# A change to a kernel

A Trainium2 kernel in raw Bass. Each change is traced through the code before it is run; then its result is given, and at the end why.

## The inputs

From the reference program:

~~~python
kernel_name = 'mk_hybrid_d1_jaxref_r4_5c62de'
~~~

The reference program's inputs, by name, type and shape:

~~~text
L0_attn_a_x: float32 [4, 512, 512]
L0_attn_a_gamma: float32 [512]
L0_attn_a_beta: float32 [512]
L0_attn_a_W1: float32 [128, 512]
L0_attn_a_b1: float32 [128]
L0_attn_a_W2: float32 [64, 128]
L0_attn_a_b2: float32 [64]
L0_attn_a_W3: float32 [1, 64]
L0_attn_a_b3: float32 [1]
L0_attn_a_Wqkv: float32 [192, 512]
L0_attn_a_bqkv: float32 [192]
L0_attn_a_Wout: float32 [512, 64]
L0_attn_a_bout: float32 [512]
L0_attn_b_W_attn: float32 [512, 1536]
L0_attn_b_W_proj: float32 [512, 512]
L0_attn_b_lambda_q1: float32 [512]
L0_attn_b_lambda_k1: float32 [512]
L0_attn_b_lambda_q2: float32 [512]
L0_attn_b_lambda_k2: float32 [512]
L0_ffn_w_gate_up: float32 [4096, 512]
L0_ffn_w_down: float32 [512, 2048]
~~~

## The kernel

This version passes the check below. Parts that the changes do not touch are left out, as marked.

~~~python
from collections import Counter
from contextlib import ExitStack
import concourse.bass as bass
from concourse import mybir
ALU = mybir.AluOpType
ACT = mybir.ActivationFunctionType
AX = mybir.AxisListType
F32 = mybir.dt.float32
F32R = mybir.dt.float32r
BF16 = mybir.dt.bfloat16
F16 = mybir.dt.float16
P = 128
B, S, D = 4, 512, 512
NT = S // P
ND = D // P
# ... lines 16 to 18 left out
HB, HDB = 16, 16
INTER = 2048
NI = INTER // P
# ... lines 22 to 33 left out
    def wait_ge(self, sem, value):
        if value > self.seen.get(sem.name, 0):
            self.engine.wait_ge(sem, value)
            self.seen[sem.name] = value
class Chain:
    def __init__(self, queue, sem):
        self.queue, self.sem, self.count = queue, sem, 0
# ... lines 41 to 57 left out
        k.pool, k.sp = Queue(nc.gpsimd), Queue(nc.sync)
        queues = (k.pe, k.dve, k.act, k.pool, k.sp)
        def signal(name):
            return ctx.enter_context(nc.semaphore(name))
        def sb(mem, name, shape, dt=F32):
            return mem.enter_context(nc.sbuf_tensor(name, shape, dt))
        k.flag, k.sb = signal, sb
# ... lines 65 to 86 left out
        for queue in queues:
# ... lines 88 to 102 left out
        for queue in queues:
            queue.wait_ge(a.x_added, B * NT)
        x_added = feed_forward(k, "ffn1", None)
        load_root(k)
        for queue in queues:
            queue.wait_ge(x_added, NT * UNITS_F)
        x_added = attention_b(k)
        load_root(k)
        for queue in queues:
# ... lines 112 to 133 left out
CHUNK = 16
# ... lines 135 to 148 left out
    order = [step for part in FIRST for step in (("project", 0, part), ("split_w2",))[:1 + (part == "turn1")]]
    order.append(("act_row", 0, 1))
    rounds, behind = [], []
# ... lines 152 to 175 left out
    order = [("own_keys", n) for n in range(KEYS_AHEAD)] + [("values", 0)] + [("turn", 0, t) for t in range(NT)]
    side, weighted, places = [], [], []
# ... lines 178 to 185 left out
    def place():
        while places and ("scores", places[0][1], CHUNK - 1, 1) not in order[-3:]:
            order.append(places.pop(0))
# ... lines 189 to 222 left out
    steps = []
# ... lines 224 to 233 left out
    sb, signal = k.sb, k.flag
# ... lines 235 to 245 left out
    a.x_added = signal("x_added_a")
# ... lines 247 to 249 left out
    sb, signal = k.sb, k.flag
# ... lines 251 to 294 left out
    p.ln_var_made, p.ln_sd_made, p.x_shift_made, p.y_made, p.z_made, p.x_plus_y = (
        signal(n) for n in ("ln_var_made", "ln_sd_made", "x_shift_made", "y_made", "z_made", "x_plus_y"))
    p.z_turned, p.xn_made, p.h_done, p.words_made, p.row_bias_made = (
        signal(n) for n in ("z_turned", "xn_made", "h_done", "words_made", "row_bias_made"))
    p.largest_made, p.largest_turned, p.largest_spread, p.scale_made, p.parts_made = (
        signal(n) for n in ("largest_made", "largest_turned", "largest_spread", "scale_made", "parts_made"))
# ... lines 301 to 303 left out
        signal(n) for n in ("qk_done", "qk_hi_made", "qk_split", "v_done", "v_made"))
    p.act_row_made, p.w2_split = signal("act_row_made"), signal("w2_split")
    p.pair_in_made, p.pair_out, p.mid_made, p.mid_read = (
        signal(n) for n in ("pair_in_made", "pair_out", "mid_made", "mid_read"))
# ... lines 308 to 313 left out
def pairs(k, p, a):
    nc, d, ps, x = k.nc, k.d, k.ps, k.x
    pe, dve, act, pool, sp, chain = k.pe, k.dve, k.act, k.pool, k.sp, k.dve_chain
# ... lines 317 to 352 left out
        queue = nc.scalar if t % 2 else nc.sync
# ... lines 354 to 581 left out
    def scalar(kind, *at):
# ... lines 583 to 637 left out
        elif kind == "pair":
            tile, r = at
            act.wait_ge(p.small, p.small_all)
            for g in range(2):
                n = 32 * tile + 2 * r + g
                bank = 2 * (n % 2)
# ... lines 644 to 692 left out
def attention_a(k, p, a, mem, nth):
    nc, ps, x = k.nc, k.ps, k.x
    pe, dve, act, pool, sp, chain = k.pe, k.dve, k.act, k.pool, k.sp, k.dve_chain
    sb, signal = k.sb, k.flag
    N_EX, N_KEYS = 16, 28
    EXP_BANKS, OUT_BANK, SIDE_BANK = (4, 5), 6, 7
# ... lines 699 to 713 left out
        signal(n) for n in ("edges_made", "own_keys_made", "v_aug_made", "mask_turned", "mask_t_made"))
    scores_done, maxes_made, maxes_turned, max_t_made = (
        signal(n) for n in ("scores_done", "maxes_made", "maxes_turned", "max_t_made"))
    exp_in, ex_made, weighted_done, ao_t_made = (
        signal(n) for n in ("exp_in", "ex_made", "weighted_done", "ao_t_made"))
    sums_turned, ao_made, ao_turned, feat_made, out_done = (
        signal(n) for n in ("sums_turned", "ao_made", "ao_turned", "feat_made", "out_done"))
# ... lines 721 to 723 left out
    for step in nth:
        if step[0] not in ("turn", "place", "divide", "feature", "project_a"):
            continue
        bank = SIDE_BANK
        if step[0] in ("divide", "feature", "project_a") and step[1] == B - 1:
            bank, users = (SIDE_BANK, *EXP_BANKS)[users % 3], users + 1
        side_bank[step], side_before[step] = bank, last.get(bank)
        last[bank] = step
    def side_free(step):
        before = side_before[step]
# ... lines 734 to 783 left out
    def tensor(kind, *at):
        step = (kind, *at)
        if kind == "turn":
            b, t = at
            side_free(step)
            bank = ps[:, SIDE_BANK, 0:S // 2].bitcast(BF16)
# ... lines 790 to 881 left out
    def vector(kind, *at):
# ... lines 883 to 889 left out
        elif kind == "divide":
            b, t = at
            sums = ps[:, side_bank[step], 0:2 * P].rearrange("p (u c r) -> p u c r", u=2, r=32)
# ... lines 893 to 902 left out
        elif kind == "project_a":
            b, t = at
            dve.wait_ge(out_done, nth[step])
            nc.vector.tensor_tensor(x[:, NT * b + t, :], x[:, NT * b + t, :], ps[:, side_bank[step], :],
                                    ALU.add).then_inc(a.x_added, 1)
            dve.wait_ge(a.x_added, nth[step])
            x_statistics(k, NT * b + t)
    def scalar(kind, *at):
        step = (kind, *at)
        if kind == "turn":
# ... lines 913 to 915 left out
            nc.scalar.activation(mask_t[:, b % 2, t, :], ps[:, SIDE_BANK, 0:S // 2].bitcast(BF16),
                                 ACT.Copy).then_inc(mask_t_made, 1)
# ... lines 918 to 938 left out
        elif kind == "weighted" and at[1:] == (1, GROUPS - 1, 1):
# ... lines 940 to 943 left out
            nc.scalar.activation(ao_t[:, c % 3, :], ps[:, OUT_BANK, :], ACT.Copy).then_inc(ao_t_made, 1)
        elif kind == "feature":
            b, t = at
            act.wait_ge(ao_turned, nth[step])
            nc.scalar.activation(ao_feat[0:KA, t % 2, :], ps[0:KA, side_bank[step], 0:P],
                                 ACT.Copy).then_inc(feat_made, 1)
    def gpsimd(kind, *at):
# ... lines 951 to 959 left out
        elif kind == "own_keys":
# ... lines 961 to 966 left out
            if n >= N_KEYS:
                before, h_before = divmod(n - N_KEYS, CHUNK)
                pool.wait_ge(exp_in, nth_exp(before, 1, h_before, 1) + 1)
            nc.gpsimd.tensor_scalar(own_keys(n), a.ks[:, c // 2, c % 2, :], a.own_step[:, h:h + 1], None,
                                    ALU.mult).then_inc(own_keys_made, 1)
            own_keys_so_far[0] = n + 1
    own_keys_so_far = [0]
    def v_aug_so_far(n):
        before = list(nth)[:list(nth).index(("own_keys", n))]
        return 4 * sum(step[0] == "values" for step in before)
    def sync(kind, *at):
        if kind == "place":
            c, = at
            sp.wait_ge(max_t_made, c + 1)
            sp.wait_ge(scores_done, 2 * CHUNK * (c + 1))
# ... lines 982 to 986 left out
        values = values.rearrange("p w t h e -> p (w t) h e")
    return values.rearrange("p t (u g c) e -> p (t u) g c e", u=2, c=4)[:, :, g]
OC = 2
CHUNKS = NI // OC
PAIRS = B // 2
# ... lines 992 to 999 stand in the diff
    def wait_ge(self, sem, value):
# ... lines 1001 to 1038 stand in the diff
    pe, dve, act, pool, sp = (Since(queue, k.ffn_before) for queue in (k.pe, k.dve, k.act, k.pool, k.sp))
    WU = ND * 2 * OC * P
    out_dram = d["out"].rearrange("b (t p) n -> b p t n", p=P)
    def signal(part):
# ... lines 1043 to 1049 stand in the diff
    difference_made, operand_hi, lo_by_dve, lo_by_pool = (
# ... lines 1051 to 1058 stand in the diff
        signal(n) for n in ("inner_high_made", "inner_low_made", "in_hi_made", "in_made", "down_done"))
    with ExitStack() as mem:
        raw_up = k.sb(mem, name + "_raw_up", [P, 2, ND, 2, P])
        raw_down = k.sb(mem, name + "_raw_down", [P, 2, D])
        sums = k.sb(mem, name + "_sums", [P, 4, 2, P])
        a_hi = k.sb(mem, name + "_a_hi", [P, 2, 7, 2, P], F32R)
        a_lo = k.sb(mem, name + "_a_lo", [P, 2, 7, 2, P], F32R)
        d_hi = k.sb(mem, name + "_d_hi", [P, 2, OC, D], F32R)
        d_lo = k.sb(mem, name + "_d_lo", [P, 2, OC, D], F32R)
        z = k.sb(mem, name + "_z", [P, NT, D])
# ... lines 1069 to 1100 stand in the diff
                queue.wait_ge(lo_by_dve, len(of_dve) * p + of_dve.index(n) + 1)
        def wait_for_turned(queue, b, halves):
# ... lines 1103 to 1116 stand in the diff
                b, f = at
                pe.wait_ge(z_made, b + 1)
                if b:
                    pe.wait_ge(by_dve if f % 2 else by_act, 2 * b + f // 2 if b > 1 else f // 2 + 1)
                for t in range(NT):
                    i = nc.tensor.transpose(ps[:, turn_bank(b, f), t * P:t * P + P], z[:, t, f * P:f * P + P],
                                            k.ident[:, :])
# ... lines 1124 to 1169 stand in the diff
                    pe.wait_ge(by_dve if t % 2 else by_act, 2 * B)
                n = 0
                for i_part, w_part in ((in_hi, d_hi), (in_lo, d_hi), (in_hi, d_lo)):
                    for o in range(OC):
                        i = nc.tensor.matmul(ps[:, bank, :], i_part[:, b, o, t * P:t * P + P], w_part[:, w, o, :],
                                             start=n == 0, stop=n == 3 * OC - 1)
                        n += 1
                i.then_inc(down_done, 1)
        def vector(kind, *at):
            if kind == "norm":
                b, = at
                dve.wait_ge(z_turned, ND * b)
                if b == 2:
                    operands_made(dve, 0)
                for t in range(NT):
                    n = NT * b + t
                    i = nc.vector.tensor_scalar(z[:, t, :], x[:, n, :], k.x_mv[:, n, 0:1], k.x_rs[:, n:n + 1],
                                                ALU.subtract, ALU.mult)
                i.then_inc(z_made, 1)
            elif kind == "turned" and at[1] % 2:
                b, f = at
                dve.wait_ge(z_turned, ND * b + f + 1)
                if b > 1:
                    operands_made(dve, 0)
                nc.vector.tensor_copy(z_t[:, b % 2, f, :], ps[:, turn_bank(b, f), :]).then_inc(by_dve, 1)
            elif kind == "difference":
                p, n = at
                if n == 1:
                    dve.wait_ge(z_turned, 2 * ND * (p + 1))
                    wait_for_turned(dve, 2 * p + 1, 1)
                    i = nc.vector.tensor_tensor(t_1, b_12, b_11, ALU.subtract)
                elif n == 2:
                    wait_for_turned(dve, 2 * p + 1, 2)
# ... lines 1203 to 1208 stand in the diff
                    wait_for_low(dve, p, 5)
                    dve.wait_ge(difference_made, 4 * p + 2)
                    i = nc.vector.tensor_tensor(t_4, b_21, t_2, ALU.subtract)
                i.then_inc(difference_made, 1)
# ... lines 1213 to 1261 stand in the diff
                nc.vector.tensor_tensor(x[:, n, :], x[:, n, :], ps[:, 6 + t % 2, :], ALU.add).then_inc(x_added, 1)
                if c % CHUNKS == CHUNKS - 1 and not stored:
                    dve.wait_ge(x_added, v + 1)
                    x_statistics(k, n)
        def scalar(kind, *at):
            if kind == "split":
# ... lines 1268 to 1281 stand in the diff
            elif kind == "turned" and at[1] % 2 == 0:
                b, f = at
                act.wait_ge(z_turned, ND * b + f + 1)
                if b > 1:
                    operands_made(act, 0)
                nc.scalar.activation(z_t[:, b % 2, f, :], ps[:, turn_bank(b, f), :], ACT.Copy).then_inc(by_act, 1)
            elif kind == "operand":
                p, n = at
# ... lines 1290 to 1318 stand in the diff
                act.wait_ge(inner_high_made if b else inner_low_made, s + 1)
                act.wait_ge(down_done, 2 * NT * (s // 2))
                nc.scalar.activation(in_hi[:, b, s % 2, :], inner[:, :], ACT.Copy).then_inc(in_hi_made, 1)
        def gpsimd(kind, *at):
            if kind == "sums":
# ... lines 1324 to 1342 stand in the diff
                pool.wait_ge(down_hi_made, s + 1)
                nc.gpsimd.tensor_tensor(d_lo[:, s // 2 % 2, s % 2, :], raw_down[:, s % 2, :],
                                        d_hi[:, s // 2 % 2, s % 2, :].bitcast(F32),
                                        ALU.subtract).then_inc(down_lo_made, 1)
# ... lines 1347 to 1386 stand in the diff
HU = 4
UNITS_B = HB // HU
UNITS = B * UNITS_B
TILES, LAG = HU * NT, 6
def order_of_attention_b():
    order, side, light, divisions, due, half_done = [], [], [], [], [], []
# ... lines 1393 to 1395 left out
    def divide(n, piece):
        order.append(("divide_b", n, piece))
        if n % UNITS_B == UNITS_B - 1 and piece % 2:
            side.append(("project_b", n // UNITS_B, piece // 2))
    def advance():
        if half_done:
            step = half_done.pop()
            order.append((*step, 1))
            if step[0] == "project_b":
                light.append(("stats_b", step[1], step[2]))
            return
        step = side.pop(0)
        if step[0] in ("values_b", "product_b", "project_b"):
            order.append((*step, 0))
            half_done.append(step)
            return
        order.append(step)
# ... lines 1413 to 1439 left out
    side, due = due[:NT // 2], due[NT // 2:]
# ... lines 1441 to 1443 left out
    rows, own, sums = iter(()), iter(()), iter(())
    query_key = []
    for m in range(TILES * (UNITS + 1) + LAG + HU + 4):
# ... lines 1447 to 1463 left out
        if i == (LAG + HU) % TILES and 1 <= n <= UNITS:
            sums = iter([("weighted_b", n - 1, t) for t in range(NT)])
# ... lines 1466 to 1490 left out
def attention_b(k):
    nc, d, ps, x = k.nc, k.d, k.ps, k.x
    pe, dve, act, pool, sp, chain = k.pe, k.dve, k.act, k.pool, k.sp, k.dve_chain
    signal = k.flag
    ROWS, N_EX, SCALE = 97, 10, HDB ** -0.5
    O1_BANKS, O2_BANKS, SUM_BANK, SIDE = (0, 1, 2), (3, 4), 5, (6, 7)
    LAST_BANKS = O1_BANKS + O2_BANKS[:1]
    order = order_of_attention_b()
    nth = numbered(order)
    small, qk_weights, v_weights, proj_weights = (
        signal(n) for n in ("small_b", "weights_b_qk", "weights_b_v", "weights_b_proj"))
    ones_made, zb_made, zb_turned, zt_made, vb_done, vb_made = (
        signal(n) for n in ("ones_made", "zb_made", "zb_turned", "zt_made", "vb_done", "vb_made"))
    qk_done, hi_made, lo_made, max_in, max_made, maxes_turned, max_t_made = (
        signal(n) for n in ("qkb_done", "hi_made", "lo_made", "max_in", "max_made", "maxes_turned_b", "max_t_made_b"))
    exp_in, ex_made, ex_added, ex_added_last, weighted_done, out_sums, sums_done, sums_made = (
        signal(n) for n in ("exp_in_b", "ex_made_b", "ex_added", "ex_added_last", "weighted_done_b", "out_sums",
                            "sums_done", "sums_made"))
    divided, proj_done, x_added, lam_made, lam_exp, lam_spread, q_scale_made = (
        signal(n) for n in ("divided", "proj_done", "x_added_b", "lam_made", "lam_exp", "lam_spread", "q_scale_made"))
# ... lines 1511 to 1515 left out
    for step in order:
        if step[0] in ("turn_b", "place_b", "sums_b") or (
                step[0] in ("values_b", "product_b", "project_b") and step[3] == 0):
            bank = SIDE[len(side_bank) % 2]
# ... lines 1520 to 1523 left out
    def side_free(key):
        before = side_before[key]
# ... lines 1526 to 1539 left out
    with ExitStack() as mem:
        sb = k.sb
# ... lines 1542 to 1589 left out
        def add_exponentials(queue, engine, done, n, t, g, heads, before):
# ... lines 1591 to 1598 left out
            first = ex[:, tile_at(n, 0, g) % N_EX, :] if t == 1 else ex_sum[:, g, :]
            engine.tensor_tensor(ex_sum[:, g, :], first, ex[:, i % N_EX, :], ALU.add).then_inc(done, 1)
        def tensor(kind, *at):
# ... lines 1602 to 1610 left out
            elif kind == "values_b":
                b, t, half = at
                bank = side_bank[step[:3]]
# ... lines 1614 to 1622 left out
            elif kind == "product_b":
                n, i, half = at
                b, c, bank = n // UNITS_B, n % UNITS_B, side_bank[step[:3]]
# ... lines 1626 to 1662 left out
            elif kind == "weighted_b":
# ... lines 1664 to 1668 left out
                for g in range(HU):
                    i, first = tile_at(n, t, g), P * c + 32 * g
# ... lines 1671 to 1686 left out
            elif kind == "project_b":
                b, t, half = at
                bank = side_bank[step[:3]]
# ... lines 1690 to 1870 left out
    one = np.eye(16, dtype=np.float32)
    a["own_head"] = np.concatenate([np.repeat(one, 2, axis=0)] * (HALVES // 2) + [one])
    oc, chunks = 2, NI // 2
    up = of("ffn_w_gate_up").reshape(2, chunks, oc, P, ND, P).transpose(1, 5, 4, 0, 2, 3).reshape(chunks, P, -1)
    down = of("ffn_w_down").T.reshape(chunks, oc, P, D).transpose(0, 2, 1, 3).reshape(chunks, P, -1)
# ... lines 1876 to 1884 left out
    second = (np.arange(P) // HDB % 2).astype(np.float32)
# ... lines 1886 to 1898 left out
~~~

## The check

Each version is built for the chip and then run in the instruction-level simulator with its race detector on. The run must end, and the outputs must be finite and agree with the reference within bounds. A version can fail by a data race, a semaphore race, a deadlock, NaN or inf, wrong values, a read of memory that it has not written, or a refusal by the build. The simulator fills memory that was never written with NaN and refuses most reads of bytes that still belong to an earlier tile.

## Change 1, to the kernel above

~~~diff
--- before.py
+++ after.py
@@ -992,8 +992,14 @@
 UNITS_F = PAIRS * NI
 A_PLACE = {1: 0, 2: 1, 4: 2, 5: 3, 6: 4, 7: 5, 3: 6}
 PRODUCTS = (1, 6, 5, 2, 7, 3, 4)
-FIRST_PRODUCTS = (1, 2, 5, 3, 6, 7, 4)
-LOW_BY_POOL = (3, 4)
+OPERANDS = (1, 2, 3, 8, 6, 5, 7, 4)
+LOW_BY_POOL = (3, 7)
+def plain(s):
+    return s % NI == 0
+def plain_to(s):
+    return s // NI + 1
+def products_of(s):
+    return (11, 21, 12, 22) if plain(s) else PRODUCTS
 class Since:
     def __init__(self, queue, before):
         self.queue, self.before = queue, before
@@ -1001,38 +1007,43 @@
         if value > 0:
             self.queue.wait_ge(sem, value + self.before.get(sem.name, 0))
 def order_of_feed_forward():
-    order = [("load", 0), ("load", 1), ("split", 0, 0), ("norm", 0)] + [("turned", 0, f) for f in range(ND)]
-    order += [("norm", 1), ("operand", 0, 1), ("operand", 0, 2)] + [("turned", 1, f) for f in range(ND)]
-    order += [("product", 0, 1), ("first_copy", 0), ("sums", 0), ("difference", 0, 1), ("operand", 0, 5),
-              ("split", 0, 1), ("split", 0, 2), ("product", 0, 2), ("gate_low", 0), ("operand", 0, 3),
-              ("difference", 0, 2), ("operand", 0, 6), ("product", 0, 5), ("fifth_copy", 0), ("difference", 0, 3),
-              ("operand", 0, 7), ("product", 0, 3), ("difference", 0, 4), ("operand", 0, 4), ("product", 0, 6),
-              ("second_sum", 0), ("sums", 1), ("split", 1, 0), ("split", 1, 1), ("product", 0, 7), ("third_sum", 0),
-              ("up_high", 0), ("gate_high", 0), ("split", 1, 2), ("split_down", 0), ("load", 2), ("inner_high", 0),
-              ("low_high", 0), ("product", 0, 4), ("up_low", 0), ("inner_low", 0), ("low_low", 0), ("norm", 2)]
+    def split(s):
+        return [("split", s, part) for part in ((0, 1) if plain(s) else (2, 0, 1))] if s < UNITS_F else []
+    def load_up(s):
+        return [("load_up", s)] if s < UNITS_F else []
+    def behind(s):
+        steps = [("split_down", s)] + [("load_down", s + 2)] * (s + 2 < UNITS_F)
+        return steps + [("sums", s + 2)] * (s + 2 < UNITS_F and not plain(s + 2))
+    order = [("load_up", 0), ("load_down", 0), ("load_up", 1), ("load_down", 1)] + split(0) + load_up(2)
+    order += [("norm", 0)] + [("turned", 0, f) for f in range(ND)] + [("norm", 1), ("sums", 1)]
+    order += [("operand", 0, 1), ("operand", 0, 2)] + [("turned", 1, f) for f in range(ND)]
+    order += [("product", 0, 11), ("product", 0, 21), ("operand", 0, 3), ("operand", 0, 8), ("product", 0, 12),
+              ("product", 0, 22), ("difference", 0, 1), ("difference", 0, 2), ("operand", 0, 6), ("operand", 0, 5)]
+    order += split(1) + load_up(3) + [("gate_low", 0), ("difference", 0, 3), ("operand", 0, 7), ("difference", 0, 4),
+                                      ("operand", 0, 4), ("gate_high", 0), ("inner_low", 0), ("inner_high", 0),
+                                      ("low_low", 0), ("low_high", 0)] + behind(0) + [("norm", 2)]
     for s in range(1, UNITS_F):
         side = [[], []]
         if s == 1:
             side = [[("turned", 2, f) for f in range(ND)] + [("norm", 3)], [("turned", 3, f) for f in range(ND)]]
         elif s % 2 == 0:
-            side = [[("down", s // 2 - 1, b, t) for t in range(NT)] for b in (1, 0)]
+            side = [[("down", s // 2 - 1, b, t) for t in range(NT)] for b in (0, 1)]
+        if plain(s):
+            order += [("product", s, 11), ("operand", 1, 6), ("operand", 1, 5), ("gate_low", s)] + split(s + 1)
+            order += load_up(s + 3) + [("product", s, 21)] + side[0]
+            order += [("product", s, 12), ("gate_high", s), ("difference", 1, 3), ("operand", 1, 7),
+                      ("difference", 1, 4), ("operand", 1, 4)] + behind(s)
+            order += side[1] + [("inner_low", s), ("low_low", s), ("product", s, 22), ("inner_high", s), ("low_high", s)]
+            continue
         if s == NI - 2:
-            order += [("difference", 1, i) for i in range(1, 4)]
-        after = {}
-        if s == NI - 1:
-            after = {n: [("operand", 1, n)] for n in PRODUCTS}
-            after[5].append(("difference", 1, 4))
-        next_split = s + 1 < UNITS_F
-        order += [("product", s, 1), ("first_copy", s)] + after.get(1, []) + [("sums", s + 1)] * next_split
-        order += [("product", s, 6), ("second_sum", s)] + after.get(6, [])
-        order += [("product", s, 5), ("fifth_copy", s)] + after.get(5, [])
-        order += [("split", s + 1, part) for part in range(2)] * next_split
-        order += [("product", s, 2), ("gate_low", s)] + after.get(2, []) + side[0]
-        order += [("product", s, 7), ("third_sum", s)] + after.get(7, [])
-        order += [("product", s, 3), ("gate_high", s), ("up_high", s)] + after.get(3, [])
-        order += [("split", s + 1, 2)] * next_split + [("split_down", s)] + [("load", s + 2)] * (s + 2 < UNITS_F)
-        order += side[1] + [("inner_high", s), ("low_high", s), ("product", s, 4), ("up_low", s), ("inner_low", s),
-                            ("low_low", s)] + after.get(4, [])
+            order += [("difference", 1, 1), ("difference", 1, 2)]
+        after = {n: [("operand", 1, 8 if n == 4 else n)] if s == NI - 1 else [] for n in (1, 2, 3, 4)}
+        order += [("product", s, 1), ("first_copy", s)] + after[1] + split(s + 1)[:1]
+        order += [("product", s, 6), ("second_sum", s)] + split(s + 1)[1:] + load_up(s + 3)
+        order += [("product", s, 5), ("fifth_sum", s), ("product", s, 2), ("gate_low", s)] + after[2] + side[0]
+        order += [("product", s, 7), ("up_high", s), ("product", s, 3), ("gate_sum", s), ("gate_high", s)] + after[3]
+        order += behind(s) + side[1] + [("inner_high", s), ("low_high", s), ("product", s, 4), ("up_low", s),
+                                        ("inner_low", s), ("low_low", s)] + after[4]
     return order + [("down", UNITS_F // 2 - 1, b, t) for b in (1, 0) for t in range(NT)]
 def feed_forward(k, name, stored):
     nc, d, ps, x = k.nc, k.d, k.ps, k.x
@@ -1043,7 +1054,8 @@
         if part not in k.ffn_flags:
             k.ffn_flags[part] = k.flag(f"ffn_{part}")
         return k.ffn_flags[part]
-    loaded = [signal("loaded_even"), signal("loaded_odd")]
+    up_loaded = [signal("up_loaded_even"), signal("up_loaded_odd")]
+    down_loaded = [signal("down_loaded_even"), signal("down_loaded_odd")]
     var_made, sd_made, x_added = (k.flag(f"{name}_{n}") for n in ("var_made", "sd_made", "x_added"))
     z_made, z_turned, by_act, by_dve = (
         signal(n) for n in ("z_made", "z_turned", "turned_by_act", "turned_by_dve"))
@@ -1051,8 +1063,8 @@
         signal(n) for n in ("difference_made", "operand_hi", "lo_by_dve", "lo_by_pool"))
     sums_made, w_hi_made, w_lo_made, down_hi_made, down_lo_made = (
         signal(n) for n in ("sums_made", "w_hi_made", "w_lo_made", "down_hi_made", "down_lo_made"))
-    product_done, first_made, fifth_made, second_made, third_made = (
-        signal(n) for n in ("product_done", "first_made", "fifth_made", "second_made", "third_made"))
+    product_done, first_made, fifth_made, second_made = (
+        signal(n) for n in ("product_done", "first_made", "fifth_made", "second_made"))
     gate_low_made, gate_sum_made, gate_high_made, up_high_made, up_low_made = (
         signal(n) for n in ("gate_low_made", "gate_sum_made", "gate_high_made", "up_high_made", "up_low_made"))
     inner_high_made, inner_low_made, in_hi_made, in_made, down_done = (
@@ -1069,32 +1081,43 @@
         z_t = k.sb(mem, name + "_z_t", [P, 2, ND, S])
         b_hi = k.sb(mem, name + "_b_hi", [P, 7, 2, S], F32R)
         b_lo = k.sb(mem, name + "_b_lo", [P, 7, 2, S], F32R)
-        first, second, third, fifth, gate_0, gate_1, up_0, up_1 = (
-            k.sb(mem, name + "_" + part, [P, S])
-            for part in ("first", "second", "third", "fifth", "gate_0", "gate_1", "up_0", "up_1"))
+        first = k.sb(mem, name + "_first", [P, 2, S])
+        second, fifth, gate_0, gate_1, up_0, up_1 = (
+            k.sb(mem, name + "_" + part, [P, S]) for part in ("second", "fifth", "gate_0", "gate_1", "up_0", "up_1"))
         in_hi = k.sb(mem, name + "_in_hi", [P, 2, OC, S], F32R)
         in_lo = k.sb(mem, name + "_in_lo", [P, 2, OC, S], F32R)
         t_1, t_2, t_3, t_4 = z[:, 0:2, :], z[:, 2:4, :], z_t[:, 1, 0:2, :], z[:, 0:2, :]
         b_11, b_21, b_12, b_22 = z_t[:, 0, 0:2, :], z_t[:, 0, 2:4, :], z_t[:, 1, 0:2, :], z_t[:, 1, 2:4, :]
-        operand_of = {1: b_11, 2: b_21, 3: b_22, 4: t_4, 5: t_1, 6: t_2, 7: t_3}
+        operand_of = {1: b_11, 2: b_21, 3: b_22, 4: t_4, 5: t_1, 6: t_2, 7: t_3, 8: b_12}
         differences_before = {4: 4, 5: 1, 6: 2, 7: 3}
-        operand_order = (FIRST_PRODUCTS, PRODUCTS)
-        low_order = [[[n for n in one if (n in LOW_BY_POOL) == by_pool] for by_pool in (False, True)]
-                     for one in operand_order]
+        by_queue = [[n for n in OPERANDS if (n in LOW_BY_POOL) == by_pool] for by_pool in (False, True)]
+        def products_before(s):
+            return 7 * s - 3 * plain_to(s - 1) if s > 0 else 0
         def products_to(s, n):
-            return 7 * s + (PRODUCTS if s else FIRST_PRODUCTS).index(n) + 1
+            return products_before(s) + products_of(s).index(n) + 1
+        def sevens_to(s):
+            return s + 1 - plain_to(s)
+        def parts_to(s, part):
+            before = 3 * s - plain_to(s - 1) if s else 0
+            return before + (part + 1 if plain(s) else (2, 0, 1).index(part) + 1)
+        def last_part(s):
+            return parts_to(s, 1)
+        def place(n):
+            return 3 if n == 8 else n - 1
         def bank_x(s):
             return ps[:, 3 * (s % 2), :]
         def bank_y(s):
             return ps[:, 3 * (s % 2) + 1, :]
         def bank_z(s):
             return ps[:, 3 * (s % 2) + 2, :]
+        def nth_down(c, b, t):
+            return 2 * NT * c + NT * (b if c < UNITS_F // 2 - 1 else 1 - b) + t
         def turn_bank(b, f):
             return 6 + f % 2 if b > 1 else (6, 7, 4, 5)[f]
         def hi_of(p, n):
-            return 7 * p + operand_order[p].index(n) + 1
+            return 8 * p + OPERANDS.index(n) + 1
         def wait_for_low(queue, p, n):
-            of_dve, of_pool = low_order[p]
+            of_dve, of_pool = by_queue
             if n in LOW_BY_POOL:
                 queue.wait_ge(lo_by_pool, len(of_pool) * p + of_pool.index(n) + 1)
             else:
@@ -1103,14 +1126,15 @@
             queue.wait_ge(by_act, 2 * b + halves)
             queue.wait_ge(by_dve, 2 * b + halves)
         def operands_made(queue, p):
-            queue.wait_ge(operand_hi, 7 * p + 7)
-            queue.wait_ge(lo_by_dve, 5 * p + 5)
+            queue.wait_ge(operand_hi, 8 * p + 8)
+            queue.wait_ge(lo_by_dve, 6 * p + 6)
             queue.wait_ge(lo_by_pool, 2 * p + 2)
         def parts_of(s, part):
             i = s % 2
-            at = (slice(0, 2), slice(2, 3), slice(3, 7))[part]
+            tiles = 2 if plain(s) else 1
+            at = (slice(0, 2), slice(2, 2 + tiles), slice(3, 7))[part]
             to = [halves[:, i, at].rearrange("p i h n -> p (i h) n") for halves in (a_hi, a_lo)]
-            source = (raw_up[:, i, :, 0, :], raw_up[:, i, 2:4, 1, :], sums.rearrange("p i h n -> p (i h) n"))[part]
+            source = (raw_up[:, i, :, 0, :], raw_up[:, i, ND - 2 * tiles:ND, 1, :], sums.rearrange("p i h n -> p (i h) n"))[part]
             return source, *to
         def tensor(kind, *at):
             if kind == "turned":
@@ -1124,46 +1148,53 @@
                 i.then_inc(z_turned, 1)
             elif kind == "product":
                 s, n = at
-                p = s // NI
-                bank = bank_x(s) if n in (1, 2) else bank_y(s) if n in (6, 7, 4) else bank_z(s)
-                if n == 1:
+                if n in (1, 11):
                     pe.wait_ge(gate_low_made, s - 1)
-                elif n == 6:
-                    pe.wait_ge(up_low_made, s - 1)
+                elif n in (6, 21):
+                    pe.wait_ge(inner_low_made, s - 1)
+                    if plain(s - 1):
+                        pe.wait_ge(inner_high_made, s)
+                elif n in (5, 12):
+                    pe.wait_ge(gate_high_made, s - 1)
+                    pe.wait_ge(by_dve, 4 if s else 0)
+                elif n == 22:
+                    pe.wait_ge(inner_low_made, s)
                     pe.wait_ge(by_act, 4)
-                elif n == 5:
-                    pe.wait_ge(gate_sum_made, s - 1)
-                    if s:
-                        pe.wait_ge(by_dve, 4)
                 elif n == 2:
-                    pe.wait_ge(first_made, s + 1)
+                    pe.wait_ge(first_made, sevens_to(s))
                 elif n == 7:
-                    pe.wait_ge(second_made, s + 1)
+                    pe.wait_ge(second_made, sevens_to(s))
                 elif n == 3:
-                    pe.wait_ge(fifth_made, s + 1)
+                    pe.wait_ge(fifth_made, sevens_to(s))
                 elif n == 4:
-                    pe.wait_ge(third_made, s + 1)
-                part = 0 if n in (1, 2) else 1 if n == 4 else 2
-                opens = n in (1, 6, 5)
-                place = n - 1
-                for m, (b_part, a_part) in enumerate(((b_hi, a_hi), (b_lo, a_hi), (b_hi, a_lo))):
-                    if m == 0:
-                        pe.wait_ge(w_hi_made, 3 * s + part + 1)
-                        pe.wait_ge(operand_hi, hi_of(p, n))
-                    elif m == 1:
-                        wait_for_low(pe, p, n)
-                    else:
-                        pe.wait_ge(w_lo_made, 3 * s + part + 1)
-                    for h in range(2):
-                        i = nc.tensor.matmul(bank, a_part[:, s % 2, A_PLACE[n], h, :], b_part[:, place, h, :],
-                                             start=opens and (m, h) == (0, 0), stop=(m, h) == (2, 1),
-                                             skip_group_check=not opens)
+                    pe.wait_ge(up_high_made, sevens_to(s))
+                bank = {1: bank_x, 2: bank_x, 11: bank_x, 6: bank_y, 7: bank_y, 4: bank_y, 21: bank_y, 5: bank_z,
+                        3: bank_z, 12: bank_z}[n](s) if n != 22 else bank_y(s + 1)
+                factors = {11: ((0, 0, 1), (0, 1, 2)), 21: ((1, 2, 1), (1, 3, 2)), 12: ((0, 0, 8), (0, 1, 3)),
+                           22: ((1, 2, 8), (1, 3, 3))}.get(n)
+                if factors is None:
+                    factors = ((0 if n in (1, 2) else 1 if n == 4 else 2, A_PLACE[n], n),)
+                opens = n not in (2, 7, 3, 4)
+                for which, (part, a_at, operand) in enumerate(factors):
+                    for m, (b_part, a_part) in enumerate(((b_hi, a_hi), (b_lo, a_hi), (b_hi, a_lo))):
+                        if m == 0:
+                            pe.wait_ge(w_hi_made, parts_to(s, part))
+                            pe.wait_ge(operand_hi, hi_of(s // NI, operand))
+                        elif m == 1:
+                            wait_for_low(pe, s // NI, operand)
+                        else:
+                            pe.wait_ge(w_lo_made, parts_to(s, part))
+                        for h in range(2):
+                            i = nc.tensor.matmul(bank, a_part[:, s % 2, a_at, h, :], b_part[:, place(operand), h, :],
+                                                 start=opens and (which, m, h) == (0, 0, 0),
+                                                 stop=(which, m, h) == (len(factors) - 1, 2, 1),
+                                                 skip_group_check=not opens)
                 i.then_inc(product_done, 1)
             elif kind == "down":
                 c, b, t = at
-                w, v = c % 2, 2 * NT * c + NT * (1 - b) + t
+                w, v = c % 2, nth_down(c, b, t)
                 bank = 6 + t % 2
-                pe.wait_ge(in_made, 4 * c + 2 + (1 if b else 2))
+                pe.wait_ge(in_made, 4 * c + 4)
                 pe.wait_ge(down_lo_made, OC * c + OC)
                 pe.wait_ge(x_added, v - 1)
                 if c == 0:
@@ -1203,6 +1234,8 @@
                     dve.wait_ge(difference_made, 4 * p + 1)
                     i = nc.vector.tensor_tensor(t_2, b_22, t_1, ALU.subtract)
                 elif n == 3:
+                    dve.wait_ge(operand_hi, hi_of(p, 8))
+                    wait_for_low(dve, p, 8)
                     i = nc.vector.tensor_tensor(t_3, b_22, b_12, ALU.subtract)
                 else:
                     dve.wait_ge(operand_hi, hi_of(p, 5))
@@ -1213,49 +1246,68 @@
             elif kind == "operand" and at[1] not in LOW_BY_POOL:
                 p, n = at
                 dve.wait_ge(operand_hi, hi_of(p, n))
-                nc.vector.tensor_tensor(b_lo[:, n - 1], operand_of[n], b_hi[:, n - 1].bitcast(F32),
+                nc.vector.tensor_tensor(b_lo[:, place(n)], operand_of[n], b_hi[:, place(n)].bitcast(F32),
                                         ALU.subtract).then_inc(lo_by_dve, 1)
             elif kind == "second_sum":
                 s, = at
                 dve.wait_ge(product_done, products_to(s, 6))
-                dve.wait_ge(first_made, s + 1)
-                nc.vector.tensor_tensor(second[:, :], first[:, :], bank_y(s), ALU.add).then_inc(second_made, 1)
-            elif kind == "third_sum":
+                dve.wait_ge(first_made, sevens_to(s))
+                dve.wait_ge(gate_sum_made, sevens_to(s) - 1)
+                nc.vector.tensor_tensor(second[:, :], first[:, s % 2, :], bank_y(s), ALU.add).then_inc(second_made, 1)
+            elif kind == "fifth_sum":
+                s, = at
+                dve.wait_ge(product_done, products_to(s, 5))
+                dve.wait_ge(up_high_made, sevens_to(s) - 1)
+                nc.vector.tensor_tensor(fifth[:, :], first[:, s % 2, :], bank_z(s), ALU.add).then_inc(fifth_made, 1)
+            elif kind == "up_high":
                 s, = at
                 dve.wait_ge(product_done, products_to(s, 7))
-                dve.wait_ge(up_high_made, s)
-                nc.vector.tensor_tensor(third[:, :], first[:, :], bank_y(s), ALU.add).then_inc(third_made, 1)
-            elif kind == "gate_high":
+                dve.wait_ge(fifth_made, sevens_to(s))
+                dve.wait_ge(inner_high_made, s)
+                nc.vector.tensor_tensor(up_1[:, :], fifth[:, :], bank_y(s), ALU.add).then_inc(up_high_made, 1)
+            elif kind == "gate_sum":
                 s, = at
                 dve.wait_ge(product_done, products_to(s, 3))
-                dve.wait_ge(second_made, s + 1)
+                dve.wait_ge(second_made, sevens_to(s))
                 dve.wait_ge(in_hi_made, 2 * s)
+                dve.wait_ge(in_made, 2 * s)
                 nc.vector.tensor_tensor(gate_1[:, :], second[:, :], bank_z(s), ALU.add).then_inc(gate_sum_made, 1)
             elif kind == "inner_high":
                 s, = at
                 dve.wait_ge(gate_high_made, s + 1)
-                dve.wait_ge(up_high_made, s + 1)
-                nc.vector.tensor_tensor(gate_1[:, :], gate_1[:, :], up_1[:, :], ALU.mult).then_inc(inner_high_made, 1)
+                if plain(s):
+                    dve.wait_ge(product_done, products_to(s, 22))
+                else:
+                    dve.wait_ge(up_high_made, sevens_to(s))
+                up = bank_y(s + 1) if plain(s) else up_1[:, :]
+                nc.vector.tensor_tensor(gate_1[:, :], gate_1[:, :], up, ALU.mult).then_inc(inner_high_made, 1)
             elif kind == "up_low":
                 s, = at
                 dve.wait_ge(product_done, products_to(s, 4))
                 dve.wait_ge(in_hi_made, 2 * s)
-                nc.vector.tensor_tensor(up_0[:, :], first[:, :], bank_y(s), ALU.add).then_inc(up_low_made, 1)
+                dve.wait_ge(in_made, 2 * s)
+                nc.vector.tensor_tensor(up_0[:, :], first[:, s % 2, :], bank_y(s), ALU.add).then_inc(up_low_made, 1)
             elif kind == "inner_low":
                 s, = at
                 dve.wait_ge(gate_low_made, s + 1)
-                dve.wait_ge(up_low_made, s + 1)
-                nc.vector.tensor_tensor(up_0[:, :], gate_0[:, :], up_0[:, :], ALU.mult).then_inc(inner_low_made, 1)
+                if plain(s):
+                    dve.wait_ge(product_done, products_to(s, 21))
+                    dve.wait_ge(in_hi_made, 2 * s)
+                    dve.wait_ge(in_made, 2 * s)
+                else:
+                    dve.wait_ge(up_low_made, sevens_to(s))
+                up = bank_y(s) if plain(s) else up_0[:, :]
+                nc.vector.tensor_tensor(up_0[:, :], gate_0[:, :], up, ALU.mult).then_inc(inner_low_made, 1)
             elif kind in ("low_high", "low_low"):
                 s, = at
                 b, inner = (1, gate_1) if kind == "low_high" else (0, up_0)
-                dve.wait_ge(in_hi_made, 2 * s + (1 if b else 2))
+                dve.wait_ge(in_hi_made, 2 * s + (1 if bool(b) != plain(s) else 2))
                 nc.vector.tensor_tensor(in_lo[:, b, s % 2, :], inner[:, :],
                                         in_hi[:, b, s % 2, :].bitcast(F32),
                                         ALU.subtract).then_inc(in_made, 1)
             elif kind == "down":
                 c, b, t = at
-                v = 2 * NT * c + NT * (1 - b) + t
+                v = nth_down(c, b, t)
                 n = NT * (2 * (c // CHUNKS) + b) + t
                 dve.wait_ge(down_done, v + 1)
                 dve.wait_ge(x_added, v + 1 - 2 * NT)
@@ -1268,14 +1320,14 @@
                 s, part = at
                 source, hi, _ = parts_of(s, part)
                 if part == 2:
-                    act.wait_ge(sums_made, 4 * s + 4)
+                    act.wait_ge(sums_made, 4 * sevens_to(s))
                 else:
-                    act.wait_ge(loaded[s % 2], 32 * (s // 2 + 1))
-                act.wait_ge(product_done, 7 * (s - 1))
+                    act.wait_ge(up_loaded[s % 2], 16 * (s // 2 + 1))
+                act.wait_ge(product_done, products_before(s - 1))
                 nc.scalar.activation(hi, source, ACT.Copy).then_inc(w_hi_made, 1)
             elif kind == "split_down":
                 s, = at
-                act.wait_ge(loaded[s % 2], 32 * (s // 2 + 1))
+                act.wait_ge(down_loaded[s % 2], 16 * (s // 2 + 1))
                 act.wait_ge(down_done, 2 * NT * (s // 2 - 1))
                 nc.scalar.activation(d_hi[:, s // 2 % 2, s % 2, :], raw_down[:, s % 2, :],
                                      ACT.Copy).then_inc(down_hi_made, 1)
@@ -1290,29 +1342,31 @@
                 if n in differences_before:
                     act.wait_ge(difference_made, 4 * p + differences_before[n])
                 else:
-                    wait_for_turned(act, 2 * p + (n == 3), 1 if n == 1 else 2)
-                if p:
-                    act.wait_ge(product_done, products_to(NI * p - 1, n))
-                nc.scalar.activation(b_hi[:, n - 1], operand_of[n], ACT.Copy).then_inc(operand_hi, 1)
+                    wait_for_turned(act, 2 * p + (n in (3, 8)), 1 if n in (1, 8) else 2)
+                if n == 4:
+                    act.wait_ge(product_done, products_to(NI * p, 22))
+                elif p:
+                    act.wait_ge(product_done, products_to(NI * p - 1, 4 if n == 8 else n))
+                nc.scalar.activation(b_hi[:, place(n)], operand_of[n], ACT.Copy).then_inc(operand_hi, 1)
             elif kind == "first_copy":
                 s, = at
                 act.wait_ge(product_done, products_to(s, 1))
-                act.wait_ge(up_low_made, s)
-                nc.scalar.activation(first[:, :], bank_x(s), ACT.Copy).then_inc(first_made, 1)
-            elif kind == "fifth_copy":
-                s, = at
-                act.wait_ge(product_done, products_to(s, 5))
-                act.wait_ge(up_high_made, s)
-                nc.scalar.activation(fifth[:, :], bank_z(s), ACT.Copy).then_inc(fifth_made, 1)
+                act.wait_ge(inner_low_made, s - 1)
+                nc.scalar.activation(first[:, s % 2, :], bank_x(s), ACT.Copy).then_inc(first_made, 1)
             elif kind == "gate_low":
                 s, = at
-                act.wait_ge(product_done, products_to(s, 2))
+                act.wait_ge(product_done, products_to(s, 11 if plain(s) else 2))
                 act.wait_ge(inner_low_made, s)
                 nc.scalar.activation(gate_0[:, :], bank_x(s), ACT.Silu).then_inc(gate_low_made, 1)
             elif kind == "gate_high":
                 s, = at
-                act.wait_ge(gate_sum_made, s + 1)
-                nc.scalar.activation(gate_1[:, :], gate_1[:, :], ACT.Silu).then_inc(gate_high_made, 1)
+                if plain(s):
+                    act.wait_ge(product_done, products_to(s, 12))
+                    act.wait_ge(in_made, 2 * s)
+                else:
+                    act.wait_ge(gate_sum_made, sevens_to(s))
+                nc.scalar.activation(gate_1[:, :], bank_z(s) if plain(s) else gate_1[:, :],
+                                     ACT.Silu).then_inc(gate_high_made, 1)
             elif kind in ("inner_high", "inner_low"):
                 s, = at
                 b, inner = (1, gate_1) if kind == "inner_high" else (0, up_0)
@@ -1324,19 +1378,22 @@
                 s, = at
                 i = s % 2
                 gate, up = raw_up[:, i, :, 0, :], raw_up[:, i, :, 1, :]
-                pool.wait_ge(loaded[i], 32 * (s // 2 + 1))
-                pool.wait_ge(w_hi_made, 3 * s)
+                pool.wait_ge(up_loaded[i], 16 * (s // 2 + 1))
+                if s > 1:
+                    pool.wait_ge(w_hi_made, parts_to(s - 1, 0))
+                    pool.wait_ge(w_lo_made, parts_to(s - 1, 0))
+                made = 4 * (sevens_to(s) - 1)
                 nc.gpsimd.tensor_tensor(sums[:, 0], up[:, 0:2], up[:, 2:4], ALU.add).then_inc(sums_made, 1)
                 nc.gpsimd.tensor_tensor(sums[:, 2], gate[:, 0:2], up[:, 0:2], ALU.subtract).then_inc(sums_made, 1)
-                pool.wait_ge(sums_made, 4 * s + 2)
+                pool.wait_ge(sums_made, made + 2)
                 nc.gpsimd.tensor_tensor(sums[:, 1], sums[:, 0], gate[:, 0:2], ALU.subtract).then_inc(sums_made, 1)
-                pool.wait_ge(sums_made, 4 * s + 3)
+                pool.wait_ge(sums_made, made + 3)
                 nc.gpsimd.tensor_tensor(sums[:, 3], gate[:, 2:4], sums[:, 1], ALU.subtract).then_inc(sums_made, 1)
-                pool.wait_ge(sums_made, 4 * s + 4)
+                pool.wait_ge(sums_made, made + 4)
             elif kind == "split":
                 s, part = at
                 source, hi, lo = parts_of(s, part)
-                pool.wait_ge(w_hi_made, 3 * s + part + 1)
+                pool.wait_ge(w_hi_made, parts_to(s, part))
                 nc.gpsimd.tensor_tensor(lo, source, hi.bitcast(F32), ALU.subtract).then_inc(w_lo_made, 1)
             elif kind == "split_down":
                 s, = at
@@ -1347,40 +1404,39 @@
             elif kind == "operand" and at[1] in LOW_BY_POOL:
                 p, n = at
                 pool.wait_ge(operand_hi, hi_of(p, n))
-                nc.gpsimd.tensor_tensor(b_lo[:, n - 1], operand_of[n], b_hi[:, n - 1].bitcast(F32),
+                nc.gpsimd.tensor_tensor(b_lo[:, place(n)], operand_of[n], b_hi[:, place(n)].bitcast(F32),
                                         ALU.subtract).then_inc(lo_by_pool, 1)
-            elif kind == "up_high":
-                s, = at
-                pool.wait_ge(third_made, s + 1)
-                pool.wait_ge(fifth_made, s + 1)
-                pool.wait_ge(inner_high_made, s)
-                nc.gpsimd.tensor_tensor(up_1[:, :], third[:, :], fifth[:, :], ALU.add).then_inc(up_high_made, 1)
         def sync(kind, *at):
-            if kind == "load":
+            if kind == "load_up":
                 s, = at
                 c, o = s % NI // OC, s % OC
-                sp.wait_ge(w_lo_made, 3 * (s - 1))
+                if s > 1:
+                    sp.wait_ge(w_lo_made, last_part(s - 2))
+                up = d["w_ffn"][c][:, 0:WU].rearrange("p (f g o n) -> p f g o n", f=ND, g=2, o=OC)
+                nc.sync.dma_start(raw_up[:, s % 2], up[:, :, :, o, :]).then_inc(up_loaded[s % 2], 16)
+            elif kind == "load_down":
+                s, = at
+                c, o = s % NI // OC, s % OC
                 sp.wait_ge(down_lo_made, s - 1)
-                up = d["w_ffn"][c][:, 0:WU].rearrange("p (f g o n) -> p f g o n", f=ND, g=2, o=OC)
-                nc.sync.dma_start(raw_up[:, s % 2], up[:, :, :, o, :]).then_inc(loaded[s % 2], 16)
                 nc.sync.dma_start(raw_down[:, s % 2, :], d["w_ffn"][c][:, WU + o * D:WU + o * D + D]).then_inc(
-                    loaded[s % 2], 16)
+                    down_loaded[s % 2], 16)
             elif kind == "down" and stored and at[0] % CHUNKS == CHUNKS - 1 and at[2] == NT - 1:
                 c, b, t = at
                 batch = 2 * (c // CHUNKS) + b
-                sp.wait_ge(x_added, 2 * NT * c + NT * (1 - b) + t + 1)
+                sp.wait_ge(x_added, nth_down(c, b, t) + 1)
                 nc.sync.dma_start(out_dram[batch], x[:, NT * batch:NT * batch + NT, :]).then_inc(stored, 16)
         x_rsqrt(k, var_made, sd_made)
         for step in order_of_feed_forward():
             for program in (tensor, vector, scalar, gpsimd, sync):
                 program(*step)
+    sevens = UNITS_F - PAIRS
     for flags, count in (
-            (loaded, 16 * UNITS_F), ((z_made,), B), ((z_turned,), ND * B), ((by_act, by_dve), 2 * B),
-            ((difference_made,), 4 * PAIRS), ((operand_hi,), 7 * PAIRS), ((lo_by_dve,), 5 * PAIRS),
-            ((lo_by_pool,), 2 * PAIRS), ((sums_made,), 4 * UNITS_F), ((w_hi_made, w_lo_made), 3 * UNITS_F),
-            ((down_hi_made, down_lo_made), UNITS_F), ((product_done,), 7 * UNITS_F),
-            ((first_made, fifth_made, second_made, third_made, gate_low_made, gate_sum_made, gate_high_made,
-              up_high_made, up_low_made, inner_high_made, inner_low_made), UNITS_F),
+            (up_loaded + down_loaded, 8 * UNITS_F), ((z_made,), B), ((z_turned,), ND * B), ((by_act, by_dve), 2 * B),
+            ((difference_made,), 4 * PAIRS), ((operand_hi,), 8 * PAIRS), ((lo_by_dve,), 6 * PAIRS),
+            ((lo_by_pool,), 2 * PAIRS), ((sums_made,), 4 * sevens), ((w_hi_made, w_lo_made), 3 * UNITS_F - PAIRS),
+            ((down_hi_made, down_lo_made), UNITS_F), ((product_done,), 7 * sevens + 4 * PAIRS),
+            ((first_made, fifth_made, second_made, gate_sum_made, up_high_made, up_low_made), sevens),
+            ((gate_low_made, gate_high_made, inner_high_made, inner_low_made), UNITS_F),
             ((in_hi_made, in_made), 2 * UNITS_F), ((down_done,), NT * UNITS_F)):
         k.ffn_before.update({flag.name: count for flag in flags})
     return x_added
~~~

### Trace

1. The hunks in order, without judgement.
- Order constants: `OPERANDS` has eight entries, `LOW_BY_POOL` becomes (3, 7), and `plain(s)` is true for units 0 and 16 of 32.
- `order_of_feed_forward`: new step order, `load` split into `load_up` and `load_down`, side order of `down` now b = 0 then 1, and a separate branch for unit 16.
- Flags: `up_loaded` and `down_loaded` replace `loaded`; `third_made` goes.
- Buffers: `first` becomes [P, 2, S], `third` goes; `place(8)` is 3, the slot of operand 4 in `b_hi` and `b_lo`.
- Counting helpers: `products_before`, `sevens_to`, `parts_to`, `nth_down`, `hi_of`.
- Tensor: products 11, 21, 12, 22 on banks x, y, z(s) and y(s+1); `down` waits on `in_made` 4c+4.
- Vector, scalar, gpsimd, sync: sums moved to DVE, plain cases read PSUM, waits renumbered. End-of-stage counts renewed.

2. Space: `first` grows from 2048 to 4096 bytes per partition and `third` frees 2048. Net zero. The semaphores rise by one in number (two more load flags, one fewer `third`).

3. Counts. `plain_to(-1)` = -1//16+1 = 0. `products_before(1)` = 7-3 = 4, (16) = 112-3 = 109, (17) = 119-6 = 113; the total is 218 = 7*30+8, as recorded. `parts_to`: unit 0 gives 1, 2; unit 1 gives 3, 4, 5 for parts 2, 0, 1; total 94 = 96-2. `sevens_to(15)` = 15, (16) = 15, (17) = 16. Each load flag receives 16 loads of 16 = 256 = 8*32. All agree.

4. Is `raw_up` overwritten early? `load_up(s)` waits for `w_lo_made` at `last_part(s - 2)`. The low split of each part follows its high split, and `sums(s-2)` is earlier on Pool. Two loads never share an in-flight flag, since the second waits for splits that needed the first. For `raw_down`, `down_lo_made` s-1 covers unit s-2. Closed.

5. Is `sums` overwritten early? `sums(s)` waits for high and low of `parts_to(s - 1, 0)`. Part 2 comes before part 0, so both readers are done. For s = 17 the previous unit is plain, and count `parts_to(16, 0)` includes all of unit 15. For s = 2, `split(1)` is issued before `behind(0)`. Closed.

6. The weight splits: part 1 of a plain unit takes `raw_up[:, i, 0:4, 1, :]` into places 2 and 3; a seven-product unit takes 2:4 into place 2. The source and destination block counts are 4/4 and 2/2. ACT waits for `products_before(s - 1)`, every product of unit s-2, before reusing `a_hi[:, s%2]`.

7. PSUM. Product 22 of unit 0 uses bank 4, also a turn bank (f = 2, copied by ACT); `pe.wait_ge(by_act, 4)` covers it. Product 6 of unit 1 opens bank 4 again; `pe.wait_ge(inner_high_made, s)` = 1 covers the reader. At unit 16, product 22 uses unit 15's bank y, and `inner_low_made` 16 follows `up_low(15)`. Bank 5 for unit 1 waits for `by_dve` 4. No open reader remains.

8. Arithmetic of the plain unit: product 11 is gate with `b_11`, `b_21` (batch 0), 21 is up with the same, 12 and 22 use `b_12`, `b_22`. `gate_low` reads x, `inner_low` reads y(s), `gate_high` reads z, and `inner_high` reads y(s+1). Each DVE multiply has one PSUM input. For a plain unit, low is made before high; `bool(b) != plain(s)` gives 2s+1 for b = 0 and 2s+2 for b = 1, matching ACT.

9. Double buffers and sums: `first_copy(s)` waits for `inner_low_made` s-1, after `up_low(s-2)`. `second_sum` waits for the previous `gate_sum`, `fifth_sum` for the previous `up_high`, and `up_high` for the previous `inner_high`. `difference` 3 overwrites `b_12`, and waits for operand 8 high and low. Closed.

10. Slot 3 shared by operands 8 and 4. Could the write of operand 4 wait on a product issued after it? The line is `if n == 4: act.wait_ge(product_done, products_to(NI * p, 22))`. For p = 0 it wants 4, and product (0, 22) is earlier in the list. For p = 1 it wants `products_to(16, 22)` = 109+4 = 113. In the branch for s = 16 the list reads: product 12, `gate_high`, `difference` 3, operand 7, `difference` 4, operand 4, `behind(16)`, then `side[1]`, `inner_low`, `low_low`, and only then product 22. ACT is therefore parked until PE passes `side[1]`.

11. Can PE pass `side[1]`? For s = 16, `side` is `down` of c = 7, b = 0 then b = 1. `side[1]` has v = `nth_down(7, 1, t)` = 56+4+t = 60, 61, 62, 63, and PE does `pe.wait_ge(x_added, v - 1)`: 59, 60, 61, 62. `x_added` is raised only by DVE's `down`. DVE has run `side[0]`, v = 56 to 59, so the count is 60. PE passes t = 0 and t = 1 and stops at t = 2, wanting 61.

12. Can DVE give 61? That is its `down` v = 60, in `side[1]`. Before it in DVE's stream stands operand (1, 4): 4 is not in `LOW_BY_POOL`, so DVE executes `dve.wait_ge(operand_hi, hi_of(p, n))` with `hi_of(1, 4)` = 8+7+1 = 16. ACT alone raises `operand_hi`, and its sixteenth increment is the copy of operand 4, parked on `product_done` 113. `Since` adds only a stage constant to shared flags and does not alter this.

13. The cycle: ACT operand 4 waits for PE product 22; PE is held at `down` (7, 1, 2) before it; that waits for DVE `down` v = 60; DVE is held at low part 4, which waits for ACT operand 4. Each engine's program follows the one list and each wait blocks its queue. The queue depth does not help, because a later step of the same stream cannot overtake a wait. At p = 1 this holds on every schedule.

14. Remaining places: the final `down` order with b reversed for c = 15 matches `nth_down`'s `1 - b`. `down` at `in_made` 4c+4 is satisfied for c = 7 by unit 15's 32. The end counts match.

15. Weighing: no race or wrong value was found in units 0 to 15, whose dependencies all point backward in the list. At unit 16 the forward wait of operand 4 closes a four-link cycle. The forecast is a hang in the first feed-forward stage.

Verdict before the run: it deadlocks (chance of passing: 3 in 100).

### Result

The version deadlocked.

~~~text
DeadlockException: Deadlock detected!
simulate(): machine quiescent with 47 timeline(s) still parked — deadlock:
  core 0 I-23172: parked on SemWait { wait: SyncWait { sync_type: semaphore, id: 184, ant_name: Some("ffn_operand_hi"), wait_mode: sem_ge_imm, wait_value: Some(16), wait_reg: None }, receive_overhead_ns: 7 }
  core 0 I-23175: parked on SemWait { wait: SyncWait { sync_type: semaphore, id: 192, ant_name: Some("ffn_product_done"), wait_mode: sem_ge_imm, wait_value: Some(113), wait_reg: None }, receive_overhead_ns: 8 }
  core 0 I-23179: parked on SemWait { wait: SyncWait { sync_type: semaphore, id: 190, ant_name: Some("ffn_down_hi_made"), wait_mode: sem_ge_imm, wait_value: Some(17), wait_reg: None }, receive_overhead_ns: 35 }
  core 0 I-23181: parked on SemWait { wait: SyncWait { sync_type: semaphore, id: 191, ant_name: Some("ffn_down_lo_made"), wait_mode: sem_ge_imm, wait_value: Some(17), wait_reg: None }, receive_overhead_ns: 0 }
  core 0 I-23220: parked on SemWait { wait: SyncWait { sync_type: semaphore, id: 178, ant_name: Some("ffn1_x_added"), wait_mode: sem_ge_imm, wait_value: Some(61), wait_reg: None }, receive_overhead_ns: 29 }
[cut]
~~~

## Trying a fix

Step 13 found this fault: ffn_product_done 113 is the ACT wait of operand (1, 4), ffn_operand_hi 16 the DVE low part, ffn1_x_added 61 the PE wait at down. Since slot 3 truly needs product 22 done, the operand step is moved behind it in the list.

~~~diff
--- before.py
+++ after.py
@@ -1033,6 +1033,7 @@
             order += load_up(s + 3) + [("product", s, 21)] + side[0]
             order += [("product", s, 12), ("gate_high", s), ("difference", 1, 3), ("operand", 1, 7),
-                      ("difference", 1, 4), ("operand", 1, 4)] + behind(s)
-            order += side[1] + [("inner_low", s), ("low_low", s), ("product", s, 22), ("inner_high", s), ("low_high", s)]
+                      ("difference", 1, 4)] + behind(s)
+            order += side[1] + [("inner_low", s), ("low_low", s), ("product", s, 22), ("inner_high", s), ("low_high", s),
+                                ("operand", 1, 4)]
             continue
         if s == NI - 2:
~~~

ACT and DVE now reach operand 4 after product 22, so every link of the cycle points backward. Its first reader is product (17, 4), later still, and operand 4 stays last in OPERANDS, so hi_of and the low counts hold. The difference in z is not overwritten meanwhile. No count or space changes. The remaining risk is a fault in units 16 to 31 or the second stage that the hang hid. Chance of passing: 88 in 100.

The patched version passed the check.

The run confirms that issuing operand (1, 4) after product (16, 22) ends the deadlock and that no second fault shows in the simulator; the patched version was not run on a chip. It cures the fault: the slot wait stays and no part of the change is lost. The patch gives up the chance to prepare operand 4 before `inner_high` and `low_high` of unit 16; directly after product 22 is another place for it by the code.

## Why change 1 failed

The deciding rule comes from the code: each engine follows one list, and a wait holds back its later steps, so a wait for a later product can be met only if neither that product nor anything before it in its engine's stream depends, directly or through other engines, on the parked step or on a step behind it in the same queue.

Before the change operand 4 had its own slot, `n - 1`, and its copy followed unit 15's product 4, on which it waited.

A chip would hang too (not run): the Trainium skill's page on debugging hangs lists an unsatisfiable set of semaphore waits as a cause.

The trace in hindsight. The forecast was right, by the real cause. Step 10 found the forward wait, and steps 11 to 13 closed the cycle. The awaited values that they derive appear in the message; the count of 60 that `x_added` reaches after `side[0]` is inferred from the code.

Step 1 is loose where it says "sums moved to DVE": the `sums` step stays on Pool, as step 4 has it, while `up_high` moves from Pool and the filling of `fifth` from ACT to DVE.

The closures in steps 2 to 9 and 14 concern lines that the patch leaves alone, and the patched version passes with them in the simulator. The trace named no second fault.

To carry over. When two operands come to share a buffer slot, find the last reader of the old contents in the issue list and check that a wait orders the overwriting copy after it and that the copy also stands after it in the list. If it stands before, follow each engine's stream between the two for a step that depends on the parked one or on a step behind it in its queue.
